# A change to a kernel

A Trainium2 kernel in raw Bass. Each change is traced through the code before it is run; then its result is given, and at the end why.

## The inputs

From the reference program:

~~~python
kernel_name = 'mk_dlrm_tower_d1_rec_r8_bd5c98'
~~~

The reference program's inputs, by name, type and shape:

~~~text
dense_ctx: float32 [2048, 16]
ids: int32 [2048, 26]
tbl_0: float32 [125000, 32]
tbl_1: float32 [1250, 32]
tbl_2: float32 [125000, 32]
tbl_3: float32 [12500, 32]
tbl_4: float32 [1250, 32]
tbl_5: float32 [125000, 32]
tbl_6: float32 [12500, 32]
tbl_7: float32 [12500, 32]
tbl_8: float32 [12500, 32]
tbl_9: float32 [1000, 32]
tbl_10: float32 [12500, 32]
tbl_11: float32 [1250, 32]
tbl_12: float32 [1000, 32]
tbl_13: float32 [12500, 32]
tbl_14: float32 [1250, 32]
tbl_15: float32 [125000, 32]
tbl_16: float32 [1000, 32]
tbl_17: float32 [1000, 32]
tbl_18: float32 [1250, 32]
tbl_19: float32 [1250, 32]
tbl_20: float32 [125000, 32]
tbl_21: float32 [1250, 32]
tbl_22: float32 [1250, 32]
tbl_23: float32 [1000, 32]
tbl_24: float32 [125000, 32]
tbl_25: float32 [1250, 32]
W_top1: float32 [272, 512]
b_top1: float32 [512]
W_top2: float32 [512, 256]
b_top2: float32 [256]
W_top3: float32 [256, 1]
L0_rec_W1: float32 [128, 26, 26]
L0_rec_b1: float32 [128]
L0_rec_W2: float32 [128, 128, 26]
L0_rec_b2: float32 [128]
~~~

## The kernel

This version passes the check below.

~~~python
import concourse.bass as bass
from concourse import mybir
from contextlib import ExitStack
F32 = mybir.dt.float32
ALU = mybir.AluOpType
ACT = mybir.ActivationFunctionType
F16 = mybir.dt.float16
BF16 = mybir.dt.bfloat16
P = 128
TOKENS, FIELDS, EMB, DENSE = 2048, 26, 32, 16
H1, H2, TOP1, TOP2 = 128, 128, 512, 256
TILES = TOKENS // P
TILES_PER_BLOCK = 2
BLOCKS = TILES // TILES_PER_BLOCK
BLOCK = TILES_PER_BLOCK * P
G = P // EMB
STEPS = P // G
HALF = STEPS // 2
HALVES = 2 * TILES_PER_BLOCK
BANK_STEPS = 4
BANKS_PER_HALF = HALF // BANK_STEPS
BANKS_PER_TILE = 2 * BANKS_PER_HALF
BANKS_PER_BLOCK = TILES_PER_BLOCK * BANKS_PER_TILE
SMALL_FIELDS = (16, 17)
SMALL_ROWS = 1000
NSMALL = len(SMALL_FIELDS)
PER_PART = 8
SMALL_PARTS = SMALL_ROWS // PER_PART
SPLITS = 3
FIRST_SMALL = TILES_PER_BLOCK
SMALL_TILES = TILES - FIRST_SMALL
NA, NB_, NC = 9, 9, 8
A0, B0, C0 = 0, 9, 18
OFF_AB = [2 * sum(NA - x for x in range(d)) for d in range(NA)]
WITHIN_AB = NA * (NA + 1)
OFF_C = [WITHIN_AB + sum(NC - x for x in range(d)) for d in range(NC)]
WITHIN = WITHIN_AB + NC * (NC + 1) // 2
CROSS = NA * NB_
SECOND = CROSS + FIELDS
COLS = WITHIN + SECOND
ONE = FIELDS
FIELDS1 = FIELDS + 1
SECOND_FROM = 3
SECOND_FIELDS = FIELDS1 - SECOND_FROM
KEPT = NC + 1
ROW_B = NA * FIELDS
WID_B = FIELDS - B0
ROW_C = ROW_B + NB_ * WID_B
PAIRS = ROW_C + NC * NC
W = PAIRS + 1
MIXED = NA + NB_
GRAM_FIELDS = NC - 1
GRAM = GRAM_FIELDS * MIXED
ALL2 = SECOND + MIXED
ONE2, ONE1, SLOT_GRAM = NC, NC + 1, NC + 2
SLOTS = NC + 3
def build(nc, dense_ctx, ids, tables, w_top1, b_top1, w_top2, b_top2, w_top3, w1, b1, w2, b2, out):
    ctx = ExitStack()
    with ctx:
        def sb(name, shape, dt=F32):
            return ctx.enter_context(nc.sbuf_tensor(name, shape, dt))
        def sem(name):
            return ctx.enter_context(nc.semaphore(name))
        ids_all = sb("ids_all", [P, TILES, FIELDS], mybir.dt.int32)
        ids_now = sb("ids_now", [P, TILES_PER_BLOCK, FIELDS], mybir.dt.int32)
        rows = [sb(f"rows{i}", [P, FIELDS * EMB]) for i in range(2)]
        raw = sb("raw", [P, STEPS, FIELDS])
        sums_flat = sb("sums", [P, FIELDS1 * W])
        sums = sums_flat[:, :].rearrange("p (j c) -> p j c", c=W)
        pairs = [sb(f"pairs{i}", [P, HALF, COLS])[:, :, :] for i in range(2)]
        diag = [sb(f"diag{i}", [P, HALF, FIELDS1, G])[:, :, :, :] for i in range(2)]
        at = 0
        for i in range(2):
            pairs.append(sums_flat[:, at:at + HALF * COLS].rearrange("p (t c) -> p t c", c=COLS))
            at += HALF * COLS
            diag.append(sums_flat[:, at:at + HALF * FIELDS1 * G].rearrange(
                "p (t j g) -> p t j g", j=FIELDS1, g=G))
            at += HALF * FIELDS1 * G
        trip1 = sb("trip1", [P, FIELDS1, BLOCK])
        trip2 = sb("trip2", [P, KEPT, BLOCK])
        weights1 = sb("weights1", [P, FIELDS1, P])
        gram = sb("gram", [P, BLOCK])
        weights2 = sb("weights2", [P, SLOTS, P])
        pair_w = sb("pair_w", [P, W])
        w1_rows = sb("w1_rows", [P, FIELDS * FIELDS])
        identity = sb("identity", [P, P])
        top1 = sb("top1", [P, 2, TOP1])
        top1_dense = sb("top1_dense", [DENSE, TOP1])
        top2 = sb("top2", [P, TOP1 // P, TOP2])
        top3 = sb("top3", [P, TOP2 // P])
        bias = sb("bias", [P, 2])
        bias_top1 = sb("bias_top1", [P, TOP1 // P])
        bias_top2 = sb("bias_top2", [P, TOP2 // P])
        dense_rows = sb("dense_rows", [P, TILES, DENSE])
        late = sb("late", [P, max(FIELDS1 * WITHIN, 8 * BLOCK)])
        z = late[:, 0:2 * BLOCK].rearrange("p (m n) -> p m n", n=BLOCK)
        hid1 = late[:, 2 * BLOCK:6 * BLOCK].rearrange("p (m n) -> p m n", n=BLOCK)
        hid2 = late[:, 6 * BLOCK:8 * BLOCK].rearrange("p (m n) -> p m n", n=BLOCK)
        wide1 = late[:, 0:FIELDS1 * WITHIN].rearrange("p (j c) -> p j c", c=WITHIN)
        wide2 = sb("wide2", [P, SLOTS, GRAM])
        w2_rows = pairs[1].rearrange("p t c -> p (t c)")[:, 0:H1 * FIELDS].rearrange(
            "p (i j) -> p i j", j=FIELDS)
        w2_t = weights1[:, 0:FIELDS, :]
        dense_t = sb("dense_t", [DENSE, TOKENS])
        y_now = sb("y_now", [1, BLOCK])
        found = sb("found", [P, SMALL_TILES, NSMALL * EMB])
        identity16 = sb("identity16", [P, P], F16)
        ids16 = sb("ids16", [P, TILES, NSMALL], F16)
        row_int = sb("row_int", [P, PER_PART], mybir.dt.int32)
        row_of = sb("row_of", [P, PER_PART])
        early = trip1[:, :, :].rearrange("p j n -> p (j n)")[0:SMALL_PARTS]
        at = 0
        small_rows = early[:, at:at + NSMALL * PER_PART * EMB]
        at += NSMALL * PER_PART * EMB
        small_parts = early[:, at:at + NSMALL * PER_PART * SPLITS * EMB // 2].bitcast(BF16).rearrange(
            "p (f a s k) -> p f a s k", f=NSMALL, a=PER_PART, s=SPLITS)
        at += NSMALL * PER_PART * SPLITS * EMB // 2
        ids_wide = early[:, at:at + SMALL_TILES * NSMALL * P // 2].bitcast(F16).rearrange(
            "p (t n) -> p t n", n=NSMALL * P)
        at += SMALL_TILES * NSMALL * P // 2
        onehot = []
        for i in range(2):
            onehot.append(early[:, at:at + PER_PART * NSMALL * P // 2].bitcast(BF16).rearrange(
                "p (a f n) -> p a f n", f=NSMALL, n=P))
            at += PER_PART * NSMALL * P // 2
        acc_first = [ctx.enter_context(nc.psum_tensor(f"acc_first{i}", [P, 512], F32)) for i in range(2)]
        acc_second = [ctx.enter_context(nc.psum_tensor(f"acc_second{i}", [P, 512], F32)) for i in range(2)]
        acc_z = [ctx.enter_context(nc.psum_tensor(f"acc_z{i}", [P, 512], F32)) for i in range(2)]
        acc_mlp = [ctx.enter_context(nc.psum_tensor(f"acc_mlp{i}", [P, 512], F32)) for i in range(2)]
        ring = acc_z + acc_mlp
        ids_loaded = sem("ids_loaded")
        ids_copied = sem("ids_copied")
        w1_loaded = sem("w1_loaded")
        w2_loaded = sem("w2_loaded")
        dense_loaded = sem("dense_loaded")
        small_loaded = sem("small_loaded")
        identity_ready = sem("identity_ready")
        identity_ones = sem("identity_ones")
        consts_ready = sem("consts_ready")
        pair_w_ready = sem("pair_w_ready")
        pair_w_raw = sem("pair_w_raw")
        ring_filled = sem("ring_filled")
        ring_emptied = sem("ring_emptied")
        wide_step = sem("wide_step")
        wide_ready = sem("wide_ready")
        gathered = [sem(f"gathered{i}") for i in range(2)]
        tiles_begun = sem("tiles_begun")
        rows_free = sem("rows_free")
        raw_ready = sem("raw_ready")
        half_ready = sem("half_ready")
        triples_done = sem("triples_done")
        triples_copied = sem("triples_copied")
        row_int_ready = sem("row_int_ready")
        small_consts = sem("small_consts")
        small_rows_loaded = sem("small_rows_loaded")
        small_split = sem("small_split")
        onehot_ready = sem("onehot_ready")
        small_done = sem("small_done")
        small_copied = sem("small_copied")
        found_copied = sem("found_copied")
        gram_ready = sem("gram_ready")
        z_done = sem("z_done")
        z_copied = sem("z_copied")
        mlp_done = sem("mlp_done")
        mlp_copied = sem("mlp_copied")
        y_stored = sem("y_stored")
        w2_jobs = [range(j, min(j + 4, FIELDS)) for j in range(0, FIELDS, 4)]
        dense_jobs = [range(t, t + 4) for t in range(0, TILES, 4)]
        wide1_jobs = [range(j, min(j + 4, FIELDS1)) for j in range(0, FIELDS1, 4)]
        wide2_jobs = [range(j, min(j + 4, SLOTS)) for j in range(0, SLOTS, 4)]
        ids_jobs = [range(t, t + 2) for t in range(0, SMALL_TILES, 2)]
        W2_FROM = len(ids_jobs)
        SUMS_FROM = W2_FROM + len(w2_jobs)
        WIDE1_FROM = SUMS_FROM + FIELDS
        WIDE2_FROM = WIDE1_FROM + len(wide1_jobs)
        DENSE_FROM = WIDE2_FROM + len(wide2_jobs)
        JOBS = DENSE_FROM + len(dense_jobs)
        RES1, RES2 = TOP1 // P, TOP2 // P
        RESULTS = RES1 + RES2 + 1
        MLP_AFTER = {1: 0, 3: 1, 5: 2, 7: 3, 11: 4, BANKS_PER_BLOCK - 1: 5}
        HALF_STEPS = G + 1 + NA + NC + 1
        def wait_for(eng, semaphore, value):
            if not isinstance(value, int) or value > 0:
                eng.wait_ge(semaphore, value)
        block = ctx.enter_context(nc.Block())
        @block.sync
        def _(sp):
            by_lane = ids.rearrange("(n t g) f -> g t n f", g=G, t=STEPS)
            for g in range(G):
                sp.dma_start(ids_all[EMB * g:EMB * (g + 1), :, :], by_lane[g]).then_inc(ids_loaded, 16)
            for n, f in enumerate(SMALL_FIELDS):
                sp.dma_start(small_rows[:, PER_PART * EMB * n:PER_PART * EMB * (n + 1)],
                             tables[f].rearrange("(p a) k -> p (a k)", a=PER_PART)).then_inc(small_rows_loaded, 16)
            sp.dma_start(w2_rows, w2).then_inc(w2_loaded, 16)
            sp.dma_start(w1_rows[:, :], w1.rearrange("i l m -> i (l m)")).then_inc(w1_loaded, 16)
            sp.dma_start(pair_w[:, PAIRS:W], b1.rearrange("(p o) -> p o", o=1)).then_inc(w1_loaded, 16)
            sp.dma_start(dense_rows[:, :, :], dense_ctx.rearrange("(n p) d -> p n d", p=P)).then_inc(
                dense_loaded, 16)
            for dst, src in (
                (bias[:, 0:1], b1.rearrange("(p o) -> p o", o=1)),
                (bias[:, 1:2], b2.rearrange("(p o) -> p o", o=1)),
                (bias_top1[:, :], b_top1.rearrange("(m p) -> p m", p=P)),
                (bias_top2[:, :], b_top2.rearrange("(m p) -> p m", p=P)),
                (top3[:, :], w_top3.rearrange("(m p) o -> p (m o)", p=P)),
                (top1[:, :, :], w_top1[0:H1 + H2, :].rearrange("(m p) n -> p m n", p=P)),
                (top1_dense[:, :], w_top1[H1 + H2:H1 + H2 + DENSE, :]),
                (top2[:, :, :], w_top2.rearrange("(m p) n -> p m n", p=P)),
            ):
                sp.dma_start(dst, src, allow_slow_non_contiguous=True).then_inc(small_loaded, 16)
            def store_y(i):
                sp.wait_ge(mlp_copied, (i + 1) * RESULTS)
                sp.dma_start(out.rearrange("n o -> o n")[:, BLOCK * i:BLOCK * (i + 1)],
                             y_now[:, :]).then_inc(y_stored, 16)
            for i in range(BLOCKS):
                sp.wait_ge(triples_copied, (i + 1) * 2 * BANKS_PER_TILE * TILES_PER_BLOCK)
                for c in range(GRAM_FIELDS):
                    sp.dma_start(gram[MIXED * c:MIXED * (c + 1), :],
                                 trip2[CROSS:CROSS + MIXED, c, :]).then_inc(gram_ready, 16)
                sp.dma_start(trip2[SECOND:ALL2, NC, :],
                             trip2[CROSS:CROSS + MIXED, NC - 1, :]).then_inc(gram_ready, 16)
                if i > 0:
                    store_y(i - 1)
            store_y(BLOCKS - 1)
            sp.wait_ge(y_stored, 16 * BLOCKS)
        @block.gpsimd
        def _(pool):
            nc.gpsimd.memset(identity[:, :], 1.0).then_inc(identity_ones, 1)
            pool.wait_ge(identity_ones, 1)
            nc.gpsimd.affine_select(out=identity[:, :], in_=identity[:, :], compare_op=ALU.is_equal,
                                    fill=0.0, base=0, pattern=[[-1, P]],
                                    channel_multiplier=1).then_inc(identity_ready, 1)
            nc.gpsimd.iota(row_int[:, :], pattern=[[1, PER_PART]], base=0,
                           channel_multiplier=PER_PART).then_inc(row_int_ready, 1)
            pool.wait_ge(ids_loaded, 16 * G)
            def gather_block(i, fields):
                for q in range(TILES_PER_BLOCK):
                    wait_for(pool, rows_free, i * TILES_PER_BLOCK + (q - 1))
                    nc.gpsimd.tensor_copy(ids_now[:, q, :], ids_all[:, i * TILES_PER_BLOCK + q, :]).then_inc(
                        ids_copied, 1)
                    pool.wait_ge(ids_copied, i * TILES_PER_BLOCK + (q + 1))
                    pool.sem_inc(tiles_begun, 1)
                    for f in fields:
                        nc.gpsimd.indirect_dma_start(
                            out=rows[q % 2][:, EMB * f:EMB * (f + 1)], out_offset=None, in_=tables[f],
                            in_offset=bass.IndirectOffsetOnAxis(ids_now[:, q, f:f + 1], 0),
                        ).then_inc(gathered[q % 2], 16)
            gather_block(0, range(FIELDS))
            with pool.Fori(1, BLOCKS) as i:
                gather_block(i, [f for f in range(FIELDS) if f not in SMALL_FIELDS])
        @block.vector
        def _(dve):
            def set_diag(n):
                for h in (n, n + 1):
                    nc.vector.memset(diag[h], 0.0).then_inc(consts_ready, 1)
                dve.wait_ge(consts_ready, 1 + n * (1 + G) + 2)
                for h in (n, n + 1):
                    for g in range(G):
                        nc.vector.memset(diag[h][EMB * g:EMB * (g + 1), :, ONE, g], 1.0).then_inc(consts_ready, 1)
                dve.wait_ge(consts_ready, 1 + (n + 2) * (1 + G))
            dve.wait_ge(row_int_ready, 1)
            nc.vector.tensor_copy(row_of[:, :], row_int[:, :]).then_inc(small_consts, 1)
            dve.wait_ge(identity_ready, 1)
            nc.vector.tensor_copy(identity16[:, :], identity[:, :]).then_inc(small_consts, 1)
            dve.wait_ge(ids_loaded, 16 * G)
            for n, f in enumerate(SMALL_FIELDS):
                nc.vector.tensor_copy(ids16[:, :, n], ids_all[:, :, f]).then_inc(small_consts, 1)
            nc.vector.memset(wide2[:, :, :], 0.0).then_inc(consts_ready, 1)
            dve.wait_ge(w1_loaded, 32)
            lm = w1_rows[:, :].rearrange("p (l m) -> p l m", m=FIELDS)
            ml = w1_rows[:, :].rearrange("p (m l) -> p l m", l=FIELDS)
            for l0, n, wid, at in ((A0, NA, FIELDS, 0), (B0, NB_, WID_B, ROW_B), (C0, NC, NC, ROW_C)):
                m0 = FIELDS - wid
                nc.vector.tensor_tensor(
                    pair_w[:, at:at + n * wid].rearrange("p (l m) -> p l m", m=wid),
                    lm[:, l0:l0 + n, m0:FIELDS], ml[:, l0:l0 + n, m0:FIELDS], ALU.add).then_inc(pair_w_raw, 1)
            dve.wait_ge(pair_w_raw, 3)
            for l0, n, wid, at in ((A0, NA, FIELDS, 0), (B0, NB_, WID_B, ROW_B), (C0, NC, NC, ROW_C)):
                first = l0 * (FIELDS + 1)
                nc.vector.tensor_copy(pair_w[:, at:at + (wid + 1) * (n - 1) + 1:wid + 1],
                                      w1_rows[:, first:first + (FIELDS + 1) * (n - 1) + 1:FIELDS + 1]
                                      ).then_inc(pair_w_ready, 1)
            dve.wait_ge(pair_w_ready, 3)
            nc.vector.tensor_copy(sums[:, ONE, :], pair_w[:, :]).then_inc(wide_step, 1)
            steps = [1]
            def settle():
                dve.wait_ge(wide_step, steps[0])
            def step(ins):
                steps[0] += 1
                ins.then_inc(wide_step, 1)
            def make_weights():
                dve.wait_ge(ring_emptied, WIDE1_FROM)
                settle()
                def strided(first, stride, n, lo, num, by):
                    v = sums_flat[:, first:first + stride * n].rearrange("p (l x) -> p x l", x=stride)
                    return v[:, lo:lo + by * (num - 1) + 1:by, :]
                groups = (
                    (A0, NA, 0, FIELDS, [(B0, NB_ + NC, 0, FIELDS, B0, 1)]),
                    (B0, NB_, ROW_B, WID_B, [(A0, NA, B0, 1, 0, FIELDS), (C0, NC, ROW_B, WID_B, NB_, 1)]),
                    (C0, NC, ROW_C, NC, [(A0, NA, C0, 1, 0, FIELDS), (B0, NB_, ROW_B + NB_, 1, 0, WID_B)]),
                )
                for l0, n, row, wid, _others in groups:
                    for d in range(n):
                        at = (OFF_AB[d] + (n - d) * (l0 == B0)) if l0 != C0 else OFF_C[d]
                        first = row + d
                        step(nc.vector.tensor_copy(
                            wide1[:, :, at:at + n - d],
                            sums[:, :, first:first + (wid + 1) * (n - d - 1) + 1:wid + 1]))
                settle()
                for second in (False, True):
                    for l0, n, _row, _wid, others in groups:
                        for c0, num, base, per_l, lo, by in others:
                            for d in range(n - second):
                                e = d + second
                                at = (OFF_AB[e] + (n - e) * (l0 == B0)) if l0 != C0 else OFF_C[e]
                                first = (l0 * W + per_l * e if second else (l0 + e) * W) + base
                                dst = wide1[:, c0:c0 + num, at:at + n - e]
                                step(nc.vector.tensor_tensor(
                                    dst, dst, strided(first, W + per_l, n - e, lo, num, by), ALU.add))
                    settle()
                by_c = wide2[:, 0:NC, 0:CROSS].rearrange("p c (a b) -> p c a b", b=NB_)
                rows_a = sums[:, :, 0:ROW_B].rearrange("p j (l m) -> p j l m", m=FIELDS)
                rows_b = sums[:, :, ROW_B:ROW_C].rearrange("p j (l m) -> p j l m", m=WID_B)
                for c in range(NC):
                    step(nc.vector.tensor_tensor(
                        by_c[:, c], rows_a[:, C0 + c, :, B0:C0],
                        rows_a[:, B0:C0, :, C0 + c].rearrange("p b a -> p a b"), ALU.add))
                step(nc.vector.tensor_copy(wide2[:, ONE2, CROSS:SECOND], sums[:, 0:FIELDS, PAIRS]))
                w_a = pair_w[:, 0:ROW_B].rearrange("p (l m) -> p l m", m=FIELDS)
                w_b = pair_w[:, ROW_B:ROW_C].rearrange("p (l m) -> p l m", m=WID_B)
                step(nc.vector.tensor_copy(wide2[:, ONE1, 0:CROSS].rearrange("p (a b) -> p a b", b=NB_),
                                           w_a[:, :, B0:C0]))
                for c0, num, dst in (
                    (0, GRAM_FIELDS, wide2[:, SLOT_GRAM, 0:GRAM].rearrange("p (c l) -> p c l", l=MIXED)),
                    (GRAM_FIELDS, 1, wide2[:, ONE1, SECOND:ALL2].rearrange("p (c l) -> p c l", l=MIXED)),
                ):
                    step(nc.vector.tensor_copy(dst[:, :, 0:NA],
                                               w_a[:, :, C0 + c0:C0 + c0 + num].rearrange("p l c -> p c l")))
                    step(nc.vector.tensor_copy(dst[:, :, NA:MIXED],
                                               w_b[:, :, NB_ + c0:NB_ + c0 + num].rearrange("p l c -> p c l")))
                settle()
                for c in range(NC):
                    step(nc.vector.tensor_tensor(
                        by_c[:, c], by_c[:, c], rows_b[:, 0:NA, :, NB_ + c], ALU.add))
                settle()
                dve.wait_ge(small_loaded, 16 * 8)
                nc.vector.tensor_scalar(bias[:, :], bias[:, :], float(EMB), None, ALU.mult).then_inc(wide_ready, 1)
            def split_small():
                dve.wait_ge(small_rows_loaded, 16 * NSMALL)
                left = small_rows.rearrange("p (f a k) -> p f a k", f=NSMALL, a=PER_PART)
                for n in range(SPLITS):
                    nc.vector.tensor_copy(small_parts[:, :, :, n, :], left).then_inc(small_split, 1)
                    dve.wait_ge(small_split, 2 * n + 1)
                    if n < SPLITS - 1:
                        nc.vector.tensor_tensor(left, left, small_parts[:, :, :, n, :],
                                                ALU.subtract).then_inc(small_split, 1)
                        dve.wait_ge(small_split, 2 * n + 2)
            def find_rows(n):
                wait_for(dve, small_done, n - 1)
                for a in range(PER_PART):
                    nc.vector.tensor_scalar(onehot[n % 2][:, a, :, :].rearrange("p f n -> p (f n)"),
                                            ids_wide[:, n, :], row_of[0:SMALL_PARTS, a:a + 1], None,
                                            ALU.is_equal).then_inc(onehot_ready, 1)
            def add_parts(n):
                dve.wait_ge(small_done, n + 1)
                nc.vector.tensor_reduce(
                    found[:, n, :].rearrange("p (f k) -> p f k", f=NSMALL),
                    acc_first[n % 2][:, 0:NSMALL * SPLITS * EMB].rearrange(
                        "p (f s k) -> p f k s", f=NSMALL, s=SPLITS),
                    mybir.AxisListType.X, ALU.add).then_inc(small_copied, 1)
            def product_tile(i, q, first=False):
                dve.wait_ge(gathered[q], i * (16 * (FIELDS - NSMALL)) + 16 * FIELDS)
                if not first:
                    n = i * TILES_PER_BLOCK + (q - FIRST_SMALL)
                    f = SMALL_FIELDS[0]
                    nc.vector.tensor_copy(rows[q][:, EMB * f:EMB * (f + NSMALL)],
                                          found[:, n, :]).then_inc(found_copied, 1)
                    dve.wait_ge(found_copied, n + 1)
                wait_for(dve, half_ready, i * (HALVES * HALF_STEPS) + 2 * q * HALF_STEPS)
                nc.vector.transpose(raw[:, :, :].rearrange("p t f -> p f t"),
                                    rows[q % 2][:, :].rearrange("p (f t) -> p f t", t=EMB)
                                    ).then_inc(raw_ready, 1)
                dve.wait_ge(raw_ready, i * TILES_PER_BLOCK + (q + 1))
                dve.sem_inc(rows_free, 1)
                for h in range(2):
                    x = raw[:, HALF * h:HALF * (h + 1), :]
                    ab = x[:, :, A0:C0].rearrange("p t (s l) -> p t s l", s=2)
                    half = 2 * q + h
                    dst = pairs[half]
                    wait_for(dve, triples_done, i * BANKS_PER_BLOCK + (BANKS_PER_HALF * (half + 1) - BANKS_PER_BLOCK))
                    for g in range(G):
                        lanes = slice(EMB * g, EMB * (g + 1))
                        nc.vector.tensor_copy(diag[half][lanes, :, 0:FIELDS, g], x[lanes]).then_inc(half_ready, 1)
                    nc.vector.tensor_copy(dst[:, :, WITHIN + CROSS:COLS], x).then_inc(half_ready, 1)
                    for d in range(NA):
                        nc.vector.tensor_tensor(
                            dst[:, :, OFF_AB[d]:OFF_AB[d] + 2 * (NA - d)].rearrange("p t (s l) -> p t s l", s=2),
                            ab[:, :, :, 0:NA - d], ab[:, :, :, d:NA], ALU.mult).then_inc(half_ready, 1)
                    for d in range(NC):
                        nc.vector.tensor_tensor(
                            dst[:, :, OFF_C[d]:OFF_C[d] + NC - d],
                            x[:, :, C0:FIELDS - d], x[:, :, C0 + d:FIELDS], ALU.mult).then_inc(half_ready, 1)
                    nc.vector.tensor_tensor(
                        dst[:, :, WITHIN:WITHIN + CROSS].rearrange("p t (a b) -> p t a b", b=NB_),
                        x[:, :, A0:B0].unsqueeze(3).broadcast_to([P, HALF, NA, NB_]),
                        x[:, :, B0:C0].unsqueeze(2).broadcast_to([P, HALF, NA, NB_]),
                        ALU.mult).then_inc(half_ready, 1)
            set_diag(0)
            split_small()
            dve.wait_ge(ring_emptied, W2_FROM)
            for n in range(SMALL_TILES + 1):
                if n < SMALL_TILES:
                    find_rows(n)
                if n >= 1:
                    add_parts(n - 1)
            dve.wait_ge(small_copied, SMALL_TILES)
            dve.wait_ge(ring_filled, SUMS_FROM)
            product_tile(0, 0, first=True)
            make_weights()
            set_diag(2)
            product_tile(0, 1, first=True)
            with dve.Fori(1, BLOCKS) as i:
                for q in range(TILES_PER_BLOCK):
                    product_tile(i, q)
        @block.tensor
        def _(pe):
            pe.wait_ge(identity_ready, 1)
            def take_bank(n):
                if n >= len(ring):
                    pe.wait_ge(ring_emptied, n - len(ring) + 1)
                return ring[n % len(ring)]
            def look_up(n):
                pe.wait_ge(onehot_ready, (n + 1) * PER_PART)
                wait_for(pe, small_copied, n - 1)
                for f in range(NSMALL):
                    for a in range(PER_PART):
                        ins = nc.tensor.matmul(
                            acc_first[n % 2][:, SPLITS * EMB * f:SPLITS * EMB * (f + 1)], onehot[n % 2][:, a, f, :],
                            small_parts[:, f, a].rearrange("p s k -> p (s k)"),
                            start=(a == 0), stop=(a == PER_PART - 1))
                ins.then_inc(small_done, 1)
            pe.wait_ge(small_consts, 2 + NSMALL)
            for n, job in enumerate(ids_jobs):
                bank = take_bank(n)
                for x, t in enumerate(job):
                    for f in range(NSMALL):
                        at = P * (NSMALL * x + f)
                        ins = nc.tensor.matmul(
                            bank[0:SMALL_PARTS, at:at + P],
                            ids16[:, FIRST_SMALL + t, f:f + 1].broadcast_to([P, SMALL_PARTS]),
                            identity16[:, :], start=True, stop=True)
                ins.then_inc(ring_filled, 1)
            pe.wait_ge(w2_loaded, 16)
            for n, job in enumerate(w2_jobs):
                bank = take_bank(W2_FROM + n)
                for x, j in enumerate(job):
                    ins = nc.tensor.transpose(bank[:, P * x:P * (x + 1)], w2_rows[:, :, j], identity[:, :])
                ins.then_inc(ring_filled, 1)
            pe.wait_ge(pair_w_ready, 3)
            for j in range(FIELDS):
                bank = take_bank(SUMS_FROM + j)
                pe.wait_ge(ring_emptied, W2_FROM + j // 4 + 1)
                nc.tensor.matmul(bank[:, 0:W], w2_t[:, j, :], pair_w[:, :], start=True, stop=True).then_inc(
                    ring_filled, 1)
                if j >= FIELDS - SMALL_TILES:
                    look_up(j - (FIELDS - SMALL_TILES))
            def weights_and_dense():
                pe.wait_ge(wide_ready, 1)
                for n, job in enumerate(wide1_jobs):
                    bank = take_bank(WIDE1_FROM + n)
                    for x, j in enumerate(job):
                        ins = nc.tensor.transpose(bank[0:WITHIN, P * x:P * (x + 1)], wide1[:, j, :], identity[:, :])
                    ins.then_inc(ring_filled, 1)
                for n, job in enumerate(wide2_jobs):
                    bank = take_bank(WIDE2_FROM + n)
                    for x, j in enumerate(job):
                        ins = nc.tensor.transpose(bank[0:GRAM, P * x:P * (x + 1)], wide2[:, j, :], identity[:, :])
                    ins.then_inc(ring_filled, 1)
                pe.wait_ge(dense_loaded, 16)
                for n, job in enumerate(dense_jobs):
                    bank = take_bank(DENSE_FROM + n)
                    for x, t in enumerate(job):
                        ins = nc.tensor.transpose(bank[0:DENSE, P * x:P * (x + 1)], dense_rows[:, t, :], identity[:, :])
                    ins.then_inc(ring_filled, 1)
                pe.wait_ge(ring_emptied, JOBS)
                pe.wait_ge(small_loaded, 16 * 8)
            def triple_banks(i, n):
                half, s = divmod(n, BANKS_PER_HALF)
                if s == 0:
                    pe.wait_ge(half_ready, i * (HALVES * HALF_STEPS) + HALF_STEPS * (half + 1))
                wait_for(pe, triples_copied, i * (2 * BANKS_PER_BLOCK) + 2 * (n - 1))
                for x in range(BANK_STEPS):
                    t = BANK_STEPS * s + x
                    nc.tensor.matmul(
                        acc_first[n % 2][0:WITHIN, FIELDS1 * G * x:FIELDS1 * G * (x + 1)],
                        pairs[half][:, t, 0:WITHIN],
                        diag[half][:, t, :, :].rearrange("p j g -> p (j g)"), start=True, stop=True)
                    ins = nc.tensor.matmul(
                        acc_second[n % 2][0:SECOND, SECOND_FIELDS * G * x:SECOND_FIELDS * G * (x + 1)],
                        pairs[half][:, t, WITHIN:COLS],
                        diag[half][:, t, SECOND_FROM:FIELDS1, :].rearrange("p j g -> p (j g)"),
                        start=True, stop=True)
                ins.then_inc(triples_done, 1)
            def layer_sums(i):
                pe.wait_ge(triples_copied, (i + 1) * (2 * BANKS_PER_BLOCK))
                for j in range(FIELDS):
                    nc.tensor.matmul(acc_z[1][:, 0:BLOCK], weights1[0:WITHIN, j, :], trip1[0:WITHIN, j, :],
                                     start=(j == 0), stop=False)
                for c in range(NC):
                    nc.tensor.matmul(acc_z[1][:, 0:BLOCK], weights2[0:CROSS, c, :], trip2[0:CROSS, c, :],
                                     start=False, stop=False)
                nc.tensor.matmul(acc_z[1][:, 0:BLOCK], weights2[0:SECOND, ONE2, :], trip2[0:SECOND, NC, :],
                                 start=False, stop=True).then_inc(z_done, 1)
                pe.wait_ge(gram_ready, (i + 1) * (16 * NC))
                nc.tensor.matmul(acc_z[0][:, 0:BLOCK], weights1[0:WITHIN, ONE, :], trip1[0:WITHIN, ONE, :],
                                 start=True, stop=False)
                nc.tensor.matmul(acc_z[0][:, 0:BLOCK], weights2[0:GRAM, SLOT_GRAM, :], gram[0:GRAM, :],
                                 start=False, stop=False)
                nc.tensor.matmul(acc_z[0][:, 0:BLOCK], weights2[0:ALL2, ONE1, :], trip2[0:ALL2, NC, :],
                                 start=False, stop=True).then_inc(z_done, 1)
            def mlp_result(i, r):
                base = i * RESULTS
                acc = acc_mlp[r % 2]
                if r < RES1:
                    if r == 0:
                        pe.wait_ge(z_copied, i * 2 + 2)
                    wait_for(pe, mlp_copied, base + max(r - 1, 0))
                    cols = slice(P * r, P * (r + 1))
                    nc.tensor.matmul(acc[:, 0:BLOCK], top1[:, 0, cols], z[:, 0, :], start=True, stop=False)
                    nc.tensor.matmul(acc[:, 0:BLOCK], top1[:, 1, cols], z[:, 1, :], start=False, stop=False)
                    ins = nc.tensor.matmul(acc[:, 0:BLOCK], top1_dense[:, cols],
                                           dense_t[:, bass.ds(i * BLOCK, BLOCK)], start=False, stop=True)
                elif r < RES1 + RES2:
                    pe.wait_ge(mlp_copied, base + RES1)
                    m = r - RES1
                    for k in range(RES1):
                        ins = nc.tensor.matmul(acc[:, 0:BLOCK], top2[:, k, P * m:P * (m + 1)], hid1[:, k, :],
                                               start=(k == 0), stop=(k == RES1 - 1))
                else:
                    pe.wait_ge(mlp_copied, base + RES1 + RES2)
                    for k in range(RES2):
                        ins = nc.tensor.matmul(acc[0:1, 0:BLOCK], top3[:, k:k + 1], hid2[:, k, :],
                                               start=(k == 0), stop=(k == RES2 - 1))
                ins.then_inc(mlp_done, 1)
            for n in range(BANKS_PER_TILE):
                triple_banks(0, n)
            weights_and_dense()
            for n in range(BANKS_PER_TILE, BANKS_PER_BLOCK):
                triple_banks(0, n)
            layer_sums(0)
            with pe.Fori(1, BLOCKS) as i:
                for n in range(BANKS_PER_BLOCK):
                    triple_banks(i, n)
                    if n in MLP_AFTER:
                        mlp_result(i - 1, MLP_AFTER[n])
                layer_sums(i)
                mlp_result(i - 1, RESULTS - 1)
            for r in range(RESULTS):
                mlp_result(BLOCKS - 1, r)
        @block.scalar
        def _(act):
            def filled(n):
                act.wait_ge(ring_filled, n + 1)
                return ring[n % len(ring)]
            for n, job in enumerate(ids_jobs):
                bank = filled(n)
                nc.scalar.copy(ids_wide[:, job[0]:job[-1] + 1, :],
                               bank[0:SMALL_PARTS, :].rearrange("p (t n) -> p t n", n=NSMALL * P)
                               ).then_inc(ring_emptied, 1)
            for n, job in enumerate(w2_jobs):
                bank = filled(W2_FROM + n)
                nc.scalar.copy(w2_t[:, job[0]:job[-1] + 1, :],
                               bank[:, 0:P * len(job)].rearrange("p (j h) -> p j h", h=P)).then_inc(ring_emptied, 1)
            for j in range(FIELDS):
                bank = filled(SUMS_FROM + j)
                nc.scalar.copy(sums[:, j, :], bank[:, 0:W]).then_inc(ring_emptied, 1)
            def weights_and_dense():
                for n, job in enumerate(wide1_jobs):
                    bank = filled(WIDE1_FROM + n)
                    nc.scalar.copy(weights1[0:WITHIN, job[0]:job[-1] + 1, :],
                                   bank[0:WITHIN, 0:P * len(job)].rearrange("p (j h) -> p j h", h=P)
                                   ).then_inc(ring_emptied, 1)
                for n, job in enumerate(wide2_jobs):
                    bank = filled(WIDE2_FROM + n)
                    nc.scalar.copy(weights2[0:GRAM, job[0]:job[-1] + 1, :],
                                   bank[0:GRAM, 0:P * len(job)].rearrange("p (j h) -> p j h", h=P)
                                   ).then_inc(ring_emptied, 1)
                for n in range(len(dense_jobs)):
                    bank = filled(DENSE_FROM + n)
                    nc.scalar.copy(dense_t[:, 4 * P * n:4 * P * (n + 1)], bank[0:DENSE, :]).then_inc(ring_emptied, 1)
                act.wait_ge(small_loaded, 16 * 8)
            def copy_triples(i, n):
                if n == 0:
                    wait_for(act, z_done, i * 2)
                act.wait_ge(triples_done, i * BANKS_PER_BLOCK + (n + 1))
                tokens = slice(BANK_STEPS * G * n, BANK_STEPS * G * (n + 1))
                nc.scalar.copy(
                    trip1[0:WITHIN, :, tokens].rearrange("p j (t g) -> p t j g", g=G),
                    acc_first[n % 2][0:WITHIN, 0:BANK_STEPS * FIELDS1 * G].rearrange(
                        "p (t j g) -> p t j g", j=FIELDS1, g=G)).then_inc(triples_copied, 1)
                nc.scalar.copy(
                    trip2[0:SECOND, :, tokens].rearrange("p j (t g) -> p t j g", g=G),
                    acc_second[n % 2][0:SECOND, 0:BANK_STEPS * SECOND_FIELDS * G].rearrange(
                        "p (t j g) -> p t j g", j=SECOND_FIELDS, g=G)[:, :, SECOND_FIELDS - KEPT:SECOND_FIELDS, :]
                ).then_inc(triples_copied, 1)
            def copy_sums(i):
                for n, m in enumerate((1, 0)):
                    act.wait_ge(z_done, i * 2 + (n + 1))
                    nc.scalar.activation(z[:, m, :], acc_z[m][:, 0:BLOCK], ACT.Identity,
                                         bias=bias[:, m:m + 1]).then_inc(z_copied, 1)
            def copy_result(i, r):
                act.wait_ge(mlp_done, i * RESULTS + (r + 1))
                if r < RES1:
                    ins = nc.scalar.activation(hid1[:, r, :], acc_mlp[r % 2][:, 0:BLOCK], ACT.Relu,
                                               bias=bias_top1[:, r:r + 1])
                elif r < RES1 + RES2:
                    m = r - RES1
                    ins = nc.scalar.activation(hid2[:, m, :], acc_mlp[r % 2][:, 0:BLOCK], ACT.Relu,
                                               bias=bias_top2[:, m:m + 1])
                else:
                    wait_for(act, y_stored, i * 16)
                    ins = nc.scalar.copy(y_now[:, :], acc_mlp[r % 2][0:1, 0:BLOCK])
                ins.then_inc(mlp_copied, 1)
            act.wait_ge(small_copied, SMALL_TILES)
            for n in range(BANKS_PER_TILE):
                copy_triples(0, n)
            weights_and_dense()
            for n in range(BANKS_PER_TILE, BANKS_PER_BLOCK):
                copy_triples(0, n)
            copy_sums(0)
            with act.Fori(1, BLOCKS) as i:
                for n in range(BANKS_PER_BLOCK):
                    copy_triples(i, n)
                    if n in MLP_AFTER:
                        copy_result(i - 1, MLP_AFTER[n])
                copy_sums(i)
                copy_result(i - 1, RESULTS - 1)
            for r in range(RESULTS):
                copy_result(BLOCKS - 1, r)
_INS = (["dense_ctx", "ids"] + [f"tbl_{f}" for f in range(FIELDS)]
        + ["W_top1", "b_top1", "W_top2", "b_top2", "W_top3", "L0_rec_W1", "L0_rec_b1", "L0_rec_W2", "L0_rec_b2"])
def kernel(**inputs):
    import numpy as _np
    import concourse.bacc as _bacc
    from concourse import mybir as _mybir
    from concourse.bass_utils import run_bass_kernel_spmd as _run
    nc = _bacc.Bacc("TRN2", target_bir_lowering=False, num_devices=1)
    arrays, args = {}, []
    for name in _INS:
        a = _np.ascontiguousarray(inputs[name])
        arrays[f"in_{name}"] = a
        args.append(nc.dram_tensor(f"in_{name}", a.shape, _mybir.dt.from_np(a.dtype), kind="ExternalInput").ap())
    y = nc.dram_tensor("out_y", (TOKENS, 1), _mybir.dt.float32, kind="ExternalOutput").ap()
    build(nc, args[0], args[1], args[2:2 + FIELDS], *args[2 + FIELDS:], y)
    r = _run(nc, [arrays], core_ids=[0])
    return r.results[0]["out_y"]
~~~

## The check

Each version is built for the chip and then run in the instruction-level simulator with its race detector on. The run must end, and the outputs must be finite and agree with the reference within bounds. A version can fail by a data race, a semaphore race, a deadlock, NaN or inf, wrong values, a read of memory that it has not written, or a refusal by the build. The simulator fills memory that was never written with NaN and refuses most reads of bytes that still belong to an earlier tile.

## Change 1, to the kernel above

~~~diff
--- before.py
+++ after.py
@@ -29,6 +29,7 @@
 SPLITS = 3
 FIRST_SMALL = TILES_PER_BLOCK
 SMALL_TILES = TILES - FIRST_SMALL
+EARLY_SMALL = 8
 NA, NB_, NC = 9, 9, 8
 A0, B0, C0 = 0, 9, 18
 OFF_AB = [2 * sum(NA - x for x in range(d)) for d in range(NA)]
@@ -101,28 +102,28 @@
         w2_rows = pairs[1].rearrange("p t c -> p (t c)")[:, 0:H1 * FIELDS].rearrange(
             "p (i j) -> p i j", j=FIELDS)
         w2_t = weights1[:, 0:FIELDS, :]
-        dense_t = sb("dense_t", [DENSE, TOKENS])
+        dense_all = sb("dense_all", [P, TOKENS])
+        dense_t = dense_all[0:DENSE, :]
         y_now = sb("y_now", [1, BLOCK])
         found = sb("found", [P, SMALL_TILES, NSMALL * EMB])
         identity16 = sb("identity16", [P, P], F16)
         ids16 = sb("ids16", [P, TILES, NSMALL], F16)
         row_int = sb("row_int", [P, PER_PART], mybir.dt.int32)
         row_of = sb("row_of", [P, PER_PART])
-        early = trip1[:, :, :].rearrange("p j n -> p (j n)")[0:SMALL_PARTS]
+        early = late[0:SMALL_PARTS, :]
         at = 0
         small_rows = early[:, at:at + NSMALL * PER_PART * EMB]
         at += NSMALL * PER_PART * EMB
         small_parts = early[:, at:at + NSMALL * PER_PART * SPLITS * EMB // 2].bitcast(BF16).rearrange(
             "p (f a s k) -> p f a s k", f=NSMALL, a=PER_PART, s=SPLITS)
         at += NSMALL * PER_PART * SPLITS * EMB // 2
-        ids_wide = early[:, at:at + SMALL_TILES * NSMALL * P // 2].bitcast(F16).rearrange(
-            "p (t n) -> p t n", n=NSMALL * P)
-        at += SMALL_TILES * NSMALL * P // 2
         onehot = []
         for i in range(2):
             onehot.append(early[:, at:at + PER_PART * NSMALL * P // 2].bitcast(BF16).rearrange(
                 "p (a f n) -> p a f n", f=NSMALL, n=P))
             at += PER_PART * NSMALL * P // 2
+        ids_wide = dense_all[0:SMALL_PARTS, 0:SMALL_TILES * NSMALL * P // 2].bitcast(F16).rearrange(
+            "p (t n) -> p t n", n=NSMALL * P)
         acc_first = [ctx.enter_context(nc.psum_tensor(f"acc_first{i}", [P, 512], F32)) for i in range(2)]
         acc_second = [ctx.enter_context(nc.psum_tensor(f"acc_second{i}", [P, 512], F32)) for i in range(2)]
         acc_z = [ctx.enter_context(nc.psum_tensor(f"acc_z{i}", [P, 512], F32)) for i in range(2)]
@@ -143,6 +144,7 @@
         ring_emptied = sem("ring_emptied")
         wide_step = sem("wide_step")
         wide_ready = sem("wide_ready")
+        wide_own = sem("wide_own")
         gathered = [sem(f"gathered{i}") for i in range(2)]
         tiles_begun = sem("tiles_begun")
         rows_free = sem("rows_free")
@@ -175,10 +177,15 @@
         WIDE2_FROM = WIDE1_FROM + len(wide1_jobs)
         DENSE_FROM = WIDE2_FROM + len(wide2_jobs)
         JOBS = DENSE_FROM + len(dense_jobs)
+        OWN_COPIES = 2 * (NA + NB_ + NC)
         RES1, RES2 = TOP1 // P, TOP2 // P
         RESULTS = RES1 + RES2 + 1
         MLP_AFTER = {1: 0, 3: 1, 5: 2, 7: 3, 11: 4, BANKS_PER_BLOCK - 1: 5}
         HALF_STEPS = G + 1 + NA + NC + 1
+        def pair_column(l0, d):
+            return OFF_C[d] if l0 == C0 else OFF_AB[d] + (NB_ - d) * (l0 == B0)
+        def pair_run(c0, num, row, wid, n, d):
+            return sums[:, c0:c0 + num, row + d:row + d + (wid + 1) * (n - d - 1) + 1:wid + 1]
         def wait_for(eng, semaphore, value):
             if not isinstance(value, int) or value > 0:
                 eng.wait_ge(semaphore, value)
@@ -298,24 +305,17 @@
                     (B0, NB_, ROW_B, WID_B, [(A0, NA, B0, 1, 0, FIELDS), (C0, NC, ROW_B, WID_B, NB_, 1)]),
                     (C0, NC, ROW_C, NC, [(A0, NA, C0, 1, 0, FIELDS), (B0, NB_, ROW_B + NB_, 1, 0, WID_B)]),
                 )
-                for l0, n, row, wid, _others in groups:
-                    for d in range(n):
-                        at = (OFF_AB[d] + (n - d) * (l0 == B0)) if l0 != C0 else OFF_C[d]
-                        first = row + d
-                        step(nc.vector.tensor_copy(
-                            wide1[:, :, at:at + n - d],
-                            sums[:, :, first:first + (wid + 1) * (n - d - 1) + 1:wid + 1]))
-                settle()
                 for second in (False, True):
-                    for l0, n, _row, _wid, others in groups:
+                    for l0, n, row, wid, others in groups:
                         for c0, num, base, per_l, lo, by in others:
                             for d in range(n - second):
                                 e = d + second
-                                at = (OFF_AB[e] + (n - e) * (l0 == B0)) if l0 != C0 else OFF_C[e]
+                                at = pair_column(l0, e)
                                 first = (l0 * W + per_l * e if second else (l0 + e) * W) + base
                                 dst = wide1[:, c0:c0 + num, at:at + n - e]
                                 step(nc.vector.tensor_tensor(
-                                    dst, dst, strided(first, W + per_l, n - e, lo, num, by), ALU.add))
+                                    dst, dst if second else pair_run(c0, num, row, wid, n, e),
+                                    strided(first, W + per_l, n - e, lo, num, by), ALU.add))
                     settle()
                 by_c = wide2[:, 0:NC, 0:CROSS].rearrange("p c (a b) -> p c a b", b=NB_)
                 rows_a = sums[:, :, 0:ROW_B].rearrange("p j (l m) -> p j l m", m=FIELDS)
@@ -407,15 +407,21 @@
             set_diag(0)
             split_small()
             dve.wait_ge(ring_emptied, W2_FROM)
-            for n in range(SMALL_TILES + 1):
-                if n < SMALL_TILES:
-                    find_rows(n)
+            for n in range(EARLY_SMALL):
+                find_rows(n)
                 if n >= 1:
                     add_parts(n - 1)
-            dve.wait_ge(small_copied, SMALL_TILES)
+            add_parts(EARLY_SMALL - 1)
             dve.wait_ge(ring_filled, SUMS_FROM)
             product_tile(0, 0, first=True)
+            for n in range(EARLY_SMALL, SMALL_TILES):
+                find_rows(n)
+                if n > EARLY_SMALL:
+                    add_parts(n - 1)
+            add_parts(SMALL_TILES - 1)
+            dve.wait_ge(small_copied, SMALL_TILES)
             make_weights()
+            dve.wait_ge(wide_own, OWN_COPIES)
             set_diag(2)
             product_tile(0, 1, first=True)
             with dve.Fori(1, BLOCKS) as i:
@@ -461,10 +467,12 @@
                 pe.wait_ge(ring_emptied, W2_FROM + j // 4 + 1)
                 nc.tensor.matmul(bank[:, 0:W], w2_t[:, j, :], pair_w[:, :], start=True, stop=True).then_inc(
                     ring_filled, 1)
-                if j >= FIELDS - SMALL_TILES:
-                    look_up(j - (FIELDS - SMALL_TILES))
+                n, odd = divmod(j - (FIELDS - 2 * EARLY_SMALL), 2)
+                if n >= 0 and odd:
+                    look_up(n)
             def weights_and_dense():
                 pe.wait_ge(wide_ready, 1)
+                pe.wait_ge(wide_own, OWN_COPIES)
                 for n, job in enumerate(wide1_jobs):
                     bank = take_bank(WIDE1_FROM + n)
                     for x, j in enumerate(job):
@@ -541,9 +549,14 @@
                         ins = nc.tensor.matmul(acc[0:1, 0:BLOCK], top3[:, k:k + 1], hid2[:, k, :],
                                                start=(k == 0), stop=(k == RES2 - 1))
                 ins.then_inc(mlp_done, 1)
+            pe.wait_ge(small_copied, EARLY_SMALL)
             for n in range(BANKS_PER_TILE):
                 triple_banks(0, n)
+            pe.wait_ge(triples_copied, 2 * BANKS_PER_TILE)
+            for n in range(EARLY_SMALL, SMALL_TILES):
+                look_up(n)
             weights_and_dense()
+            pe.wait_ge(small_copied, SMALL_TILES)
             for n in range(BANKS_PER_TILE, BANKS_PER_BLOCK):
                 triple_banks(0, n)
             layer_sums(0)
@@ -588,6 +601,16 @@
                     bank = filled(DENSE_FROM + n)
                     nc.scalar.copy(dense_t[:, 4 * P * n:4 * P * (n + 1)], bank[0:DENSE, :]).then_inc(ring_emptied, 1)
                 act.wait_ge(small_loaded, 16 * 8)
+            def own_weights():
+                act.wait_ge(small_done, SMALL_TILES)
+                act.wait_ge(ring_emptied, WIDE1_FROM)
+                act.wait_ge(wide_step, 1)
+                for l0, n, row, wid in ((A0, NA, 0, FIELDS), (B0, NB_, ROW_B, WID_B), (C0, NC, ROW_C, NC)):
+                    for c0, num in ((l0, n), (ONE, 1)):
+                        for d in range(n):
+                            at = pair_column(l0, d)
+                            nc.scalar.copy(wide1[:, c0:c0 + num, at:at + n - d],
+                                           pair_run(c0, num, row, wid, n, d)).then_inc(wide_own, 1)
             def copy_triples(i, n):
                 if n == 0:
                     wait_for(act, z_done, i * 2)
@@ -620,9 +643,9 @@
                     wait_for(act, y_stored, i * 16)
                     ins = nc.scalar.copy(y_now[:, :], acc_mlp[r % 2][0:1, 0:BLOCK])
                 ins.then_inc(mlp_copied, 1)
-            act.wait_ge(small_copied, SMALL_TILES)
             for n in range(BANKS_PER_TILE):
                 copy_triples(0, n)
+            own_weights()
             weights_and_dense()
             for n in range(BANKS_PER_TILE, BANKS_PER_BLOCK):
                 copy_triples(0, n)
~~~

### Trace

1. The hunks in order:
 - New constant `EARLY_SMALL = 8`.
 - `dense_t` becomes `dense_all[0:DENSE, :]`. `early` (small_rows, small_parts, onehot) moves from `trip1` to `late[0:SMALL_PARTS]`, and `ids_wide` moves into `dense_all`.
 - New semaphore `wide_own`.
 - `OWN_COPIES`, `pair_column` and `pair_run` are added.
 - `make_weights` drops its initial copies into `wide1` and one `settle()`. The first add now reads `pair_run`.
 - DVE handles small tiles 0..7, then `product_tile(0, 0)`, then 8..13. It waits on `wide_own` before `set_diag(2)`.
 - PE runs look_up 0..7 at odd j and 8..13 after the first tile's triples, with new waits on `small_copied`, `triples_copied` and `wide_own`.
 - ACT gains `own_weights()` and loses its wait on `small_copied`.

2. Do the moved buffers fit? WITHIN = 90+36 = 126, so `late` has max(27*126, 2048) = 3402 words. `early` uses 512 (small_rows) + 768 (small_parts) + 2*1024 (onehot) = 3328, which fits. `ids_wide` needs 14*2*128/2 = 1792 words of the 2048 in `dense_all`. A [16, 2048] tensor already reserves its bytes on all partitions, so SBUF does not grow. All offsets are whole 4-byte words, so the 2-byte views are aligned. `dense_t[:, bass.ds(i * BLOCK, BLOCK)]` now indexes a view starting at partition 0 instead of a tensor; offset and row step are unchanged. It is the one builder-dependent form and gives no concrete objection.

3. Who else uses `late`? wide1, z, hid1 and hid2. Could a wide1 write hit onehot or small_parts still in use? ACT starts with `act.wait_ge(small_done, SMALL_TILES)`. PE raises small_done to 14 on the last matmul of look_up(13), and TensorE matmuls complete in program order. look_up(13) waited for onehot_ready 112, so every find_rows write is complete, and split_small, which closed its own waits earlier, is too. The small_rows DMA is behind `small_rows_loaded`. DVE reaches `make_weights` after `add_parts(13)`, which waited for small_done 14. Both writers are covered.

4. `ids_wide` against `dense_t`: ACT fills ids_wide in seven jobs, and DVE reads after `dve.wait_ge(ring_emptied, W2_FROM)` with W2_FROM = 7. The overwrite by the dense_t copies is in ACT's `weights_and_dense`, after own_weights and thus after small_done 14. All ids_wide reads finished before onehot_ready 112. The four dense jobs then write all 2048 columns before PE passes `ring_emptied, JOBS`. Closed.

5. PE's early lookups: `divmod(j - 10, 2)`. For j = 0..9 n is negative. j = 11 gives (0,1), look_up(0); j = 17 gives (3,1), look_up(3); j = 25 gives (7,1), look_up(7). That is eight calls. look_up(0) needs onehot_ready 8, which DVE gives after set_diag(0), split_small and ring_emptied 7. DVE at n = 7 waits small_done 6, then add_parts(6) waits 7, and the trailing add_parts(7) waits 8. PE's j matmuls depend on ACT emptying the ring, and ACT waits only for ring_filled. No cycle here.

6. Does the middle stage cycle? DVE does `product_tile(0, 0)` after ring_filled 14, which also protects w2_rows in pairs[1]. PE waits small_copied 8, then runs triple banks 0..7 (half_ready up to 2*HALF_STEPS, both from that product tile). ACT copies banks 0..7, bringing triples_copied to 16, with no wait on DVE. PE's `pe.wait_ge(triples_copied, 2 * BANKS_PER_TILE)` is 16 and passes. DVE's find_rows(8) waits small_done 7 and find_rows(9) waits 8, both met. add_parts(8) at n = 9 waits 9, from look_up(8), which needs onehot_ready 72 and small_copied 7. At the end find_rows(13) waits 12, add_parts(12) 13, add_parts(13) 14. It runs through.

7. PSUM acc_first changes hands four times. DVE's early reads to PE's triples: small_copied 8. ACT's triple reads to PE's look_up(8): triples_copied 16. Between lookups, look_up(n) waits small_copied n-1, so its bank's reader is finished, while DVE reads the other bank. Last DVE reads to triple_banks(0, 8): `pe.wait_ge(small_copied, SMALL_TILES)` after weights_and_dense. ACT's next acc_first read follows triples_done 9. The two f groups in one bank are run one after the other, so a later first_mm clearing bits does not disturb a finished sum. No collision.

8. ACT's removed wait on small_copied: it guarded the trip1 alias. trip1 no longer holds early data, and the PSUM side moved to PE's wait of 8. Nothing is left uncovered.

9. Is every wide1 cell written? Group A columns: DVE writes j = 9..25, ACT 0..8 and 26. Group B: DVE 0..8 and 18..25, ACT 9..17 and 26. Group C: DVE 0..17, ACT 18..25 and 26. With `second=False` d covers range(n), so every diagonal is included. `pair_column(B0, d)` is OFF_AB[d] + 9 - d, equal to the old formula as n = 9. Values: the old copy then add becomes pair_run + strided, with shapes [P, num, n-e] on both sides; the last slice, n-e = 1, has one element. The second pass still reads dst after a `settle()`. Own rows and ONE never received additions before either, so plain copies are right.

10. Do ACT and DVE collide in wide1 while running together? Within one column group their j ranges are disjoint; across groups the columns are disjoint. The footprints interleave in a partition but share no byte. Reads of sums are by both, and reads do not conflict. These are SBUF accesses, where ACT and DVE have their own ports. A detector by bounding range could object, yet `product_tile` issues many interleaved DVE writes into pairs and diag without waits between them, which points to exact footprints.

11. ACT's inputs: rows 0..25 of sums are its own copies, closed by ring_emptied 40 = WIDE1_FROM, which it alone increments and has reached by then. Row ONE comes from DVE's first wide_step increment; DVE's next increment follows `settle()` at 1, so the wait of 1 has one meaning. OWN_COPIES = 2*26 = 52; ACT posts 18+18+16 = 52.

12. Overwriting sums: pairs[2], diag[2], pairs[3], diag[3] span 10912 words over rows 0..24. set_diag(2) follows `dve.wait_ge(wide_own, OWN_COPIES)`, so ACT's reads are complete; DVE's reads are behind its settles. PE transposes wide1 after both wide_ready and wide_own 52. ACT's later z and hid writes to late follow PE's z_done. ACT reaches own_weights after copy_triples 7 and needs nothing from DVE beyond small_done 14 and wide_step 1, so the DVE wait on wide_own cannot cycle.

13. Weighing: no fault was found. The riskiest new access is ACT's write of wide1 over onehot and small_parts in `late`, closed by `act.wait_ge(small_done, SMALL_TILES)`; next is set_diag(2) over sums, closed by the wide_own wait. What remains is the detector's view of interleaved footprints and dynamic slicing of a view. The forecast is that the version passes.

Verdict before the run: it passes the check (chance of passing: 88 in 100).

### Result

The version passed the check.

## Why change 1 passed

A near version failed with a data race:

~~~text
RaceCondition: Single-core race (core 0)
WRITE(sums) without proper synchronization with prior op READ(sums) which is Activation instruction #57, but this WRITE is only synchronized with Activation instructions through #56.
Prior Instruction I-2178 : ACT TensorCopy wait:S[wide_step]>=1 out=[dt.float32@late_set:[[3402, 128], [126, 9], [1, 9]]] in=[dt.float32@sums_set:[[12204, 128], [452, 9], [27, 9]]]  update:S[wide_own]++1
Current Instruction I-866 : DVE Memset out=[dt.float32@sums_set+3728:[[12204, 128], [1, 1728]]] mode=Const constant=0  update:S[consts_ready]++1
~~~

From that version to this one:

~~~diff
--- before.py
+++ after.py
@@ -422,4 +422,5 @@
             dve.wait_ge(small_copied, SMALL_TILES)
             make_weights()
+            dve.wait_ge(wide_own, OWN_COPIES)
             set_diag(2)
             product_tile(0, 1, first=True)
~~~

The weakest place is `sums`. `own_weights()` makes ACT a reader of it, while `set_diag(2)` zeroes `diag[2]` and `diag[3]`, which alias it. DVE's `settle()` calls cover only its own steps. PE's wait on `wide_own` does not hold DVE back. `dve.wait_ge(wide_own, OWN_COPIES)` orders ACT's reads before the memset. OWN_COPIES is 2*(9+9+8) = 52, and ACT posts 18+18+16 = 52.

The near version lacks only that line. Its message names the memset at `sums_set+3728`: 16*233 = 3728 is where `diag[2]` begins, and 1728 = 16*27*4 is its length. The earlier read, I-2178, takes 9 rows of step 452 and elements of step 27 and writes the start of `late`. That is the first copy, group A with d = 0. DVE was synchronized with Activation only through #56, and this read is #57.

The rule, from the message and the code: an overwrite on one engine needs a wait that covers the other engine's last read. On a chip the engines synchronize only through semaphores, so the near version could corrupt weights there (not run).

The trace in hindsight. The forecast was right. Step 12 decided it: it puts `set_diag(2)` behind the wait for 52 copies, and its 10912 words over rows 0..24 recount correctly (2*(3728+1728), row step 452). Steps 9 and 11 close coverage and the count of 52, and step 3 closes the aliasing in `late`. Step 2's doubt about slicing a view and step 10's doubt about interleaved footprints were left to the builder and the detector; step 10 argued by analogy with passing code. The pass settles both for the build and the simulator.

To carry over. When part of a job moves to another engine, list the buffers it reads as well as those it writes, and check that each later overwrite through an alias waits for the full count of the new reader's increments.
